# A change to a kernel

A Trainium2 kernel in raw Bass. Each change is traced through the code before it is run; then its result is given, and at the end why.

## The inputs

The reference program's inputs, by name, type and shape:

~~~text
L0_attn_x: float32 [1, 4096, 256]
L0_attn_Wq: float32 [256, 256]
L0_attn_bq: float32 [256]
L0_attn_Wk: float32 [256, 256]
L0_attn_bk: float32 [256]
L0_attn_Wv: float32 [256, 256]
L0_attn_bv: float32 [256]
L0_attn_Wo: float32 [256, 256]
L0_attn_bo: float32 [256]
L0_ffn_w1_w: float32 [1024, 256]
L0_ffn_w1_s: float32 [1024]
L0_ffn_w2_w: float32 [1024, 256]
L0_ffn_w2_s: float32 [1024]
L0_ffn_h1_w: float32 [1024, 1024]
L0_ffn_h1_s: float32 [1024]
L0_ffn_h2_w: float32 [1024, 1024]
L0_ffn_h2_s: float32 [1024]
L0_ffn_w3_w: float32 [256, 1024]
L0_ffn_w3_s: float32 [256]
~~~

## The kernel

This version passes the check below. Parts that the changes do not touch are left out, as marked.

~~~python
import concourse.bass as bass
from concourse import mybir
from contextlib import ExitStack
import numpy as np
F32 = mybir.dt.float32
F32R = mybir.dt.float32r
BF16 = mybir.dt.bfloat16
ACT = mybir.ActivationFunctionType
ALU = mybir.AluOpType
AX = mybir.AxisListType
P = 128
T = 4096
D = 256
DH = D // P
HEADS = 16
HD = D // HEADS
CH = 512
NCH = T // CH
TPC = CH // P
NT = T // P
QUAD = 4
NQUAD = HEADS // QUAD
F = 1024
FK = F // P
VW = HD + 1
VROW = HEADS * VW + (32 - VW)
PARTS = 3
TERMS = [(0, 0), (0, 1), (1, 0), (1, 1), (0, 2), (2, 0)]
SROWS = HD * len(TERMS)
TURN = -1
TURN_LAG = 4
SLACK = 28 * CH
FIRST_EARLY = 3
FIRST_AHEAD = 4
RING_R = 4
RING_K = 3
RING_P = 4
MASKED = -1e30
EPS = 1e-5
def project(nc, io, qp_d, kp_d, v_d, front):
    UNITS = 2 * DH
    NU = UNITS * NCH
    BUFS = 3
    SLOTS = 4
    with ExitStack() as ctx:
        def sb(name, shape, dt=F32):
            return ctx.enter_context(nc.sbuf_tensor("pr_" + name, shape, dt))
        def sem(name):
            return ctx.enter_context(nc.semaphore("pr_" + name))
        w = [sb(f"w{a}", [P, DH, D]) for a in "qkv"]
        turn = sb("turn", [P, P])
        bias = sb("bias", [P, UNITS])
        bv = sb("bv", [P, D])
        xt = sb("xt", [P, BUFS, DH, CH])
        cos = sb("cos", [P, BUFS, CH])
        sin = sb("sin", [P, BUFS, CH])
        lin = sb("lin", [P, 3, CH])
        t1 = sb("t1", [P, 2, CH])
        t2 = sb("t2", [P, 2, CH])
        full = sb("full", [P, 2, CH])
        rest = sb("rest", [P, 2, CH])
        parts = sb("parts", [P, SLOTS, PARTS, CH], BF16)
        vals = sb("vals", [P, 2, 2, HEADS, VW])
        main_ps = [ctx.enter_context(nc.psum_tensor(f"pr_main{i}", [P, CH], F32)) for i in range(3)]
        rot_ps = [ctx.enter_context(nc.psum_tensor(f"pr_rot{i}", [P, CH], F32)) for i in range(2)]
        v_ps = [ctx.enter_context(nc.psum_tensor(f"pr_v{i}", [P, 2, D], F32)) for i in range(2)]
        w_loaded = [sem(f"w{a}_loaded") for a in "qkv"]
        turn_loaded = sem("turn_loaded")
        bias_loaded = sem("bias_loaded")
        bv_loaded = sem("bv_loaded")
        bias_ready = sem("bias_ready")
        x_loaded = [sem(f"x_loaded{u}") for u in range(BUFS)]
        cos_loaded = [sem(f"cos_loaded{u}") for u in range(BUFS)]
        sin_loaded = [sem(f"sin_loaded{u}") for u in range(BUFS)]
        v_ones = sem("v_ones")
        main_ready = sem("main_ready")
        lin_ready = sem("lin_ready")
        rot_ready = sem("rot_ready")
        t1_ready = sem("t1_ready")
        t2_ready = sem("t2_ready")
        full_ready = sem("full_ready")
        hi_ready = sem("hi_ready")
        rest_ready = sem("rest_ready")
        mid_ready = sem("mid_ready")
        parts_ready = sem("parts_ready")
        parts_stored = [sem(f"parts_stored{s}") for s in range(SLOTS)]
        v_ready = sem("v_ready")
        v_taken = sem("v_taken")
        v_stored = [sem(f"v_stored{s}") for s in range(2)]
        block = ctx.enter_context(nc.Block())
        def load_weight(queue, i, name):
            queue.dma_start(w[i][:, :, :], io[name].rearrange("(c p) o -> p c o", p=P)).then_inc(w_loaded[i], 16)
        @block.tensor
        def _(pe):
            def main(g):
                n, m = divmod(g, UNITS)
                if m == 0:
                    pe.wait_ge(x_loaded[n % BUFS], 16 * (n // BUFS + 1))
                if n == 0 and m % DH == 0:
                    pe.wait_ge(w_loaded[m // DH], 16)
                if g >= 3:
                    pe.wait_ge(lin_ready, g - 2)
                cols = slice((m % DH) * P, (m % DH + 1) * P)
                for c in range(DH):
                    last = nc.tensor.matmul(main_ps[g % 3][:, :], w[m // DH][:, c, cols], xt[:, n % BUFS, c, :],
                                            start=(c == 0), stop=(c == DH - 1))
                last.then_inc(main_ready, 1)
            def rotate(g):
                if g == 0:
                    pe.wait_ge(turn_loaded, 16)
                if g >= 2:
                    pe.wait_ge(t2_ready, g - 1)
                pe.wait_ge(lin_ready, g + 1)
                nc.tensor.matmul(rot_ps[g % 2][:, :], turn[:, :], lin[:, g % 3, :], start=True, stop=True).then_inc(rot_ready, 1)
            def values(n, i):
                if n == 0 and i == 0:
                    pe.wait_ge(w_loaded[2], 16)
                if n > 0:
                    pe.wait_ge(v_taken, 2 * (n - 1) + i + 1)
                for j in range(2):
                    tile = slice((2 * i + j) * P, (2 * i + j + 1) * P)
                    for c in range(DH):
                        last = nc.tensor.matmul(v_ps[i][:, j, :], xt[:, n % BUFS, c, tile], w[2][:, c, :],
                                                start=(c == 0), stop=(c == DH - 1))
                last.then_inc(v_ready, 1)
            main(0)
            for g in range(NU):
                if g + 1 < NU:
                    main(g + 1)
                rotate(g)
                if g % 2 == 1:
                    values(g // UNITS, g % UNITS // 2)
        @block.scalar
        def _(act):
            def load(n):
                u = n % BUFS
                act.dma_start(xt[:, u, :, :], io["xT"][n]).then_inc(x_loaded[u], 16)
                act.dma_start(cos[:, u, :], io["cos"][n]).then_inc(cos_loaded[u], 16)
                act.dma_start(sin[:, u, :], io["sin"][n]).then_inc(sin_loaded[u], 16)
            def linear(g):
                m = g % UNITS
                act.wait_ge(main_ready, g + 1)
                if g >= 3:
                    act.wait_ge(rot_ready, g - 2)
                    act.wait_ge(t1_ready, g - 2)
                nc.scalar.activation(lin[:, g % 3, :], main_ps[g % 3][:, :], ACT.Identity, bias=bias[:, m:m + 1],
                                     scale=HD ** -0.5 if m < DH else 1.0).then_inc(lin_ready, 1)
            load_weight(act, 0, "WqT")
            act.dma_start(bias[:, :], io["bias"]).then_inc(bias_loaded, 16)
            for n in range(BUFS):
                load(n)
            act.wait_ge(bias_ready, 1)
            linear(0)
            for g in range(NU + 1):
                if g + 1 < NU:
                    linear(g + 1)
                if g < NU:
                    act.wait_ge(full_ready, g + 1)
                    if g >= SLOTS:
                        act.wait_ge(parts_stored[g % SLOTS], 16 * PARTS * (g // SLOTS))
                    nc.scalar.activation(parts[:, g % SLOTS, 0, :], full[:, g % 2, :], ACT.Copy).then_inc(hi_ready, 1)
                if g >= 1:
                    act.wait_ge(rest_ready, g)
                    nc.scalar.activation(parts[:, (g - 1) % SLOTS, 1, :], rest[:, (g - 1) % 2, :], ACT.Copy
                                         ).then_inc(mid_ready, 1)
                n, m = divmod(g, UNITS)
                if m == 1 and 1 <= n and n - 1 + BUFS < NCH:
                    act.wait_ge(v_ready, 2 * n)
                    act.wait_ge(t1_ready, UNITS * n)
                    act.wait_ge(t2_ready, UNITS * n)
                    load(n - 1 + BUFS)
                if m == 3 and 2 <= n < 2 + FIRST_EARLY:
                    for slot in range(SLOTS):
                        act.wait_ge(parts_stored[slot], 16 * PARTS * (n - 1))
                    front.load_first(act, qp_d, kp_d, n - 2)
        @block.gpsimd
        def _(pool):
            nc.gpsimd.memset(vals[:, :, :, :, :], 1.0).then_inc(v_ones, 1)
            nc.gpsimd.memset(front.vq[:, NT * QUAD * VW:], 0.0).then_inc(front.pad_ready, 1)
            for g in range(NU):
                n, m = divmod(g, UNITS)
                if m == 0:
                    pool.wait_ge(cos_loaded[n % BUFS], 16 * (n // BUFS + 1))
                pool.wait_ge(lin_ready, g + 1)
                if g >= 2:
                    pool.wait_ge(full_ready, g - 1)
                nc.gpsimd.tensor_tensor(t1[:, g % 2, :], lin[:, g % 3, :], cos[:, n % BUFS, :], ALU.mult
                                        ).then_inc(t1_ready, 1)
        @block.vector
        def _(dve):
            dve.wait_ge(bias_loaded, 16)
            nc.vector.tensor_scalar(bias[:, 0:DH], bias[:, 0:DH], HD ** -0.5, None, ALU.mult).then_inc(bias_ready, 1)
            for g in range(NU + 2):
                n, m = divmod(g, UNITS)
                if g < NU:
                    if m == 0:
                        dve.wait_ge(sin_loaded[n % BUFS], 16 * (n // BUFS + 1))
                    dve.wait_ge(rot_ready, g + 1)
                    nc.vector.tensor_tensor(t2[:, g % 2, :], rot_ps[g % 2][:, :], sin[:, n % BUFS, :], ALU.mult
                                            ).then_inc(t2_ready, 1)
                if 1 <= g <= NU:
                    dve.wait_ge(hi_ready, g)
                    if g >= 3:
                        dve.wait_ge(parts_ready, g - 2)
                    nc.vector.tensor_tensor(rest[:, (g - 1) % 2, :], full[:, (g - 1) % 2, :], parts[:, (g - 1) % SLOTS, 0, :],
                                            ALU.subtract).then_inc(rest_ready, 1)
                if g < NU:
                    dve.wait_ge(t1_ready, g + 1)
                    dve.wait_ge(t2_ready, g + 1)
                    nc.vector.tensor_tensor(full[:, g % 2, :], t1[:, g % 2, :], t2[:, g % 2, :], ALU.add
                                            ).then_inc(full_ready, 1)
                if 2 <= g:
                    dve.wait_ge(mid_ready, g - 1)
                    nc.vector.tensor_tensor(parts[:, (g - 2) % SLOTS, 2, :], rest[:, (g - 2) % 2, :],
                                            parts[:, (g - 2) % SLOTS, 1, :], ALU.subtract).then_inc(parts_ready, 1)
                if g < NU and m % 2 == 1:
                    i = m // 2
                    if g == 1:
                        dve.wait_ge(v_ones, 1)
                        dve.wait_ge(bv_loaded, 16)
                    dve.wait_ge(v_ready, 2 * n + i + 1)
                    if n > 0:
                        dve.wait_ge(v_stored[i], 32 * n)
                    for j in range(2):
                        last = nc.vector.tensor_tensor(
                            vals[:, i, j, :, 0:HD], v_ps[i][:, j, :].rearrange("p (h d) -> p h d", d=HD),
                            bv[:, :].rearrange("p (h d) -> p h d", d=HD), ALU.add)
                    last.then_inc(v_taken, 1)
        @block.sync
        def _(sp):
            sp.dma_start(turn[:, :], io["turn"]).then_inc(turn_loaded, 16)
            load_weight(sp, 2, "WvT")
            load_weight(sp, 1, "WkT")
            sp.dma_start(bv[:, :], io["bv"].partition_broadcast(P)).then_inc(bv_loaded, 16)
            for dst, src in ((front.ident32, "ident"), (front.mask32, "mask"), (front.causal, "causal")):
                sp.dma_start(dst[:, :], io[src]).then_inc(front.consts_loaded, 16)
            sp.dma_start(front.kst[SROWS:SROWS + PARTS, :, :].rearrange("p h t -> p (h t)").bitcast(F32), io["ones"]).then_inc(front.ones_loaded, 16)
            for g in range(NU):
                n, m = divmod(g, UNITS)
                sp.wait_ge(parts_ready, g + 1)
                for a in range(PARTS):
                    sp.dma_start((qp_d, kp_d)[m // DH][a, (m % DH) * P:(m % DH + 1) * P, n, :], parts[:, g % SLOTS, a, :]
                                 ).then_inc(parts_stored[g % SLOTS], 16)
                if m % 2 == 1:
                    i = m // 2
                    sp.wait_ge(v_taken, 2 * n + i + 1)
                    for j in range(2):
                        sp.dma_start(v_d[:, :, n, 2 * i + j, :].rearrange("q p e -> p q e"),
                                     vals[:, i, j, :, :].rearrange("p (q h) e -> p q (h e)", q=NQUAD)
                                     ).then_inc(v_stored[i], 16)
            for s in range(SLOTS):
                sp.wait_ge(parts_stored[s], 16 * PARTS * NU // SLOTS)
            for i in range(2):
                sp.wait_ge(v_stored[i], 32 * NCH)
def attend_plan():
    blocks = []
# ... lines 257 to 268 left out
def row_width(c, i, s):
    return CH if s < c else (i + 1) * P
def key_start(c, j):
    return max(0, j * P - c * CH)
def rows_before_keys(blocks, rows, groups):
    turn_at = {n: r for r, (n, i, _, _) in enumerate(rows) if i == TURN}
    size = [QUAD * TPC * (c * CH + (TPC + 1) * P // 2) for _, c in blocks]
    total = sum(size)
    before, r, row_cols, key_cols, start = [], 0, 0, 0, 0
    for n, j in groups:
        c = blocks[n][1]
        for h in range(QUAD):
            if (j, h) == (0, 0):
                start = key_cols
            rise = size[n + 1] if n + 1 < NQUAD * NCH else 0
            lead = size[n] + (key_cols - start) * (rise - size[n]) // size[n]
            if blocks[n][0] not in (0, NQUAD - 1):
                lead = max(size)
            goal = min(total, key_cols + lead + SLACK)
            while r < len(rows) and (row_cols < goal or rows[r][1] == TURN):
                m, i, _, s = rows[r]
                row_cols += 0 if i == TURN else row_width(blocks[m][1], i, s)
                r += 1
            assert r > turn_at[n]
            before.append(r)
            key_cols += CH - key_start(c, j)
    assert r == len(rows)
    return before
def attend(nc, io, qp_d, kp_d, v_d, max_d, o_d, front, prep):
    blocks, rows, groups = attend_plan()
    before = rows_before_keys(blocks, rows, groups)
    NB = len(blocks)
    NG = len(groups)
    last_row = {n: r for r, (n, i, _, _) in enumerate(rows) if i != TURN}
    turn_at = {n: r for r, (n, i, _, _) in enumerate(rows) if i == TURN}
    last_group = {n: g for g, (n, _) in enumerate(groups)}
    out_after = {min(g + 1, NG - 1): n for n, g in last_group.items()}
    diagonal_at = [r for r, (n, i, _, s) in enumerate(rows) if i != TURN and s == blocks[n][1]]
    diagonal = {r: k for k, r in enumerate(diagonal_at)}
    MR = PARTS * QUAD * TPC
    PREP_QUAD = NQUAD - 1
    prep_block = blocks.index((PREP_QUAD, NCH - 1))
    rows_done = min(g for g in range(NG) if before[QUAD * g + QUAD - 1] == len(rows))
    with ExitStack() as ctx:
        def sb(name, shape, dt=F32):
            return ctx.enter_context(nc.sbuf_tensor("at_" + name, shape, dt))
        def sem(name):
            return ctx.enter_context(nc.semaphore("at_" + name))
        qst = [front.qst, sb("q_stack1", [P, NCH, QUAD, CH], BF16)]
        kst = [front.kst, sb("k_stack1", [P, QUAD, T], BF16)]
        vq = [front.vq, sb("values1", [P, NT * QUAD * VW + 32 - VW])]
        probs = sb("probs", [P, RING_P, QUAD, CH])
        outs = sb("outs", [P, 2, CH])
        ident32, mask32, masked = front.ident32, front.mask32, front.masked
# ... lines 323 to 325 left out
        segmax = sb("segmax", [P, 2, QUAD * TPC, NCH])
        negmax = sb("negmax", [P, QUAD * TPC])
        maxrest = sb("maxrest", [P, QUAD * TPC])
        maxparts = sb("maxparts", [P, 2, PARTS, QUAD * TPC], BF16)
        maxrows = sb("maxrows", [MR, 2, P], BF16)
        row_ps = [ctx.enter_context(nc.psum_tensor(f"at_row{i}", [P, CH], F32)) for i in range(RING_R)]
        key_ps = [ctx.enter_context(nc.psum_tensor(f"at_key{i}", [P, CH], F32)) for i in range(RING_K)]
        o_ps = ctx.enter_context(nc.psum_tensor("at_o", [P, CH], F32))
        consts_ready = sem("consts_ready")
        pad_ready = sem("pad_ready")
        ones_loaded = [front.ones_loaded, sem("ones_loaded1")]
        first_loaded = front.first_loaded
        stacks_loaded = [sem(f"stacks_loaded{q}") for q in range(NQUAD)]
        values_loaded = [sem(f"values_loaded{q}") for q in range(NQUAD)]
        rows_ready = sem("rows_ready")
        rows_taken = sem("rows_taken")
        split = sem("split")
        maxparts_ready = sem("maxparts_ready")
        max_spilled = sem("max_spilled")
        max_stored = [sem(f"max_stored{i}") for i in range(4)]
        keys_ready = sem("keys_ready")
        probs_ready = sem("probs_ready")
        probs_used = sem("probs_used")
        out_taken = sem("out_taken")
        out_stored = [sem(f"out_stored{i}") for i in range(2)]
        block = ctx.enter_context(nc.Block())
        @block.gpsimd
        def _(pool):
            def load(u, quad):
                q_v = qp_d.rearrange("a (q h d) n t -> a q d h n t", q=NQUAD, d=HD)
                k_v = kp_d.rearrange("a (q h d) n t -> a q d h (n t)", q=NQUAD, d=HD)
                for r, (qa, ka) in enumerate(TERMS):
                    part = slice(r * HD, (r + 1) * HD)
                    for h in range(QUAD):
                        pool.dma_start(qst[u][part, :, h, :], q_v[qa, quad, :, h]).then_inc(stacks_loaded[quad], 16)
                    pool.dma_start(kst[u][part, :, :], k_v[ka, quad]).then_inc(stacks_loaded[quad], 16)
            def load_values(u, quad):
                pool.dma_start(vq[u][:, 0:NT * QUAD * VW], v_d[quad].rearrange("p n i e -> p (n i e)")
                               ).then_inc(values_loaded[quad], 16)
            load_values(0, 0)
            nc.gpsimd.memset(vq[1][:, NT * QUAD * VW:], 0.0).then_inc(pad_ready, 1)
            pool.wait_ge(first_loaded[NCH - 1], 12 * 16)
            load(1, 1)
            load_values(1, 1)
            for quad in range(2, NQUAD):
                pool.wait_ge(probs_used, last_group[(quad - 1) * NCH - 1] + 1)
                load(quad % 2, quad)
                load_values(quad % 2, quad)
            pool.wait_ge(probs_used, last_group[PREP_QUAD * NCH - 1] + 1)
            prep.fill(pool)
            prep.inverse_root(pool, 0)
        @block.sync
        def _(sp):
            def store_max(n):
                u, c = blocks[n][0] % 2, blocks[n][1]
                sp.wait_ge(rows_taken, turn_at[n] + 1)
                sp.dma_start(max_d[n].rearrange("a (r x) -> (a r) x", x=P), maxrows[:, n % 2, :]).then_inc(max_spilled, 16)
                sp.wait_ge(max_spilled, 16 * (n + 1))
                if n >= 4:
                    sp.wait_ge(max_stored[n % 4], 16 * (n // 4))
                sp.dma_start(qst[u][SROWS:SROWS + PARTS, c, :, :].rearrange("a h t -> a (h t)"), max_d[n]
                             ).then_inc(max_stored[n % 4], 16)
            def store_out(n):
                quad, c = blocks[n]
                sp.wait_ge(out_taken, n + 1)
                for h in range(QUAD):
                    sp.dma_start(o_d[c, :, quad * QUAD + h, :], outs[32 * h:32 * h + VW, n % 2, :]).then_inc(out_stored[n % 2], 16)
            sp.dma_start(kst[1][SROWS:SROWS + PARTS, :, :].rearrange("p h t -> p (h t)").bitcast(F32), io["ones"]).then_inc(ones_loaded[1], 16)
            for c in range(FIRST_EARLY, FIRST_AHEAD):
                front.load_first(sp, qp_d, kp_d, c)
            done = 0
            for g in range(NG):
                for h in range(QUAD):
                    for r in range(done, before[QUAD * g + h]):
                        n, i, _, _ = rows[r]
                        if i == TURN:
                            store_max(n)
                            if n + FIRST_AHEAD < NCH:
                                front.load_first(sp, qp_d, kp_d, n + FIRST_AHEAD)
                    done = before[QUAD * g + h]
                if g in out_after:
                    n = out_after[g]
                    store_out(n)
                    if n == prep_block:
                        prep.load_consts(sp)
                    if n == prep_block + 1:
                        sp.wait_ge(out_stored[prep_block % 2], 16 * QUAD * (prep_block // 2 + 1))
                        prep.load(sp, 0)
                if g == rows_done:
                    prep.spread(sp, 0)
            prep.store_x1(sp, 0)
            for i in range(2):
                sp.wait_ge(out_stored[i], 16 * QUAD * (NB // 2))
        @block.tensor
        def _(pe):
            def row_unit(r):
# ... lines 422 to 469 left out
            for g, (n, j) in enumerate(groups):
# ... lines 471 to 491 left out
                if 0 <= i < TPC:
                    prep.project(pe, 0, i, row_ps[i // 2])
                if i == 12:
                    prep.turn(pe, 0, row_ps)
            values(NG - 1)
        @block.vector
        def _(dve):
            def segment(r):
# ... lines 500 to 547 left out
            for i, (high, low) in enumerate((front.w1, front.w2)):
                dve.wait_ge(prep.w_loaded[i], 16)
                split_weight(dve, high[:, :, :], low[:, :, :], front.w_raw[i][:, :, :], prep.w_split, 2 * i)
                if i == 0:
                    prep.split_x1t(dve, 0, row_ps)
        @block.scalar
        def _(act):
            def take_out(n):
                act.wait_ge(probs_used, last_group[n] + 1)
                if n >= 2:
                    act.wait_ge(out_stored[n % 2], 16 * QUAD * (n // 2))
                nc.scalar.activation(outs[:, n % 2, :], o_ps[:, :], ACT.Copy).then_inc(out_taken, 1)
            for g, (n, j) in enumerate(groups):
                q0 = key_start(blocks[n][1], j)
                if g >= RING_P:
                    act.wait_ge(probs_used, g - RING_P + 1)
                for h in range(QUAD):
                    m = QUAD * g + h
                    act.wait_ge(keys_ready, m + 1)
                    nc.scalar.activation(probs[:, g % RING_P, h, q0:CH], key_ps[m % RING_K][:, q0:CH], ACT.Exp
                                         ).then_inc(probs_ready, 1)
                if g in out_after:
                    take_out(out_after[g])
class Front:
    def __init__(self, nc, ctx):
        W = DH * F
        STACK = NCH * QUAD * CH // 2
        VALUES = (NT * QUAD * VW + 32 - VW + 7) // 8 * 8
        X1T = 2 * DH * CH
        SMALL = 2 * P + 4 * FK + D + 64
        base = -(-nc.sbuf_base // 32) * 32
        ctx.enter_context(nc.sbuf_tensor("fr_words", [P, 2 * STACK + VALUES + 2 * X1T + SMALL], F32))
        def place(name, at, shape, dt=F32):
            return nc.alloc_sbuf_tensor_at("fr_" + name, shape, dt, offset=base + 4 * at)
        def sem(name):
            return ctx.enter_context(nc.semaphore("fr_" + name))
# ... lines 584 to 622 left out
        self.h2_loaded = sem("h2_loaded")
    def load_first(self, queue, qp_d, kp_d, c):
        q_v = qp_d.rearrange("a (q h d) n t -> a q d n h t", q=NQUAD, d=HD)
        k_v = kp_d.rearrange("a (q h d) n t -> a q d n h t", q=NQUAD, d=HD)
        for r, (qa, ka) in enumerate(TERMS):
            part = slice(r * HD, (r + 1) * HD)
            queue.dma_start(self.qst[part, c, :, :], q_v[qa, 0, :, c]).then_inc(self.first_loaded[c], 16)
            queue.dma_start(self.kst[part, :, c * CH:(c + 1) * CH], k_v[ka, 0, :, c]).then_inc(self.first_loaded[c], 16)
def split_weight(dve, high, low, raw, split, done):
    dve.tensor_copy(high, raw).then_inc(split, 1)
    dve.wait_ge(split, done + 1)
    dve.tensor_tensor(low, raw, high.bitcast(F32), ALU.subtract).then_inc(split, 1)
class Prepare:
    def __init__(self, nc, ctx, io, front, o_d, x1_d, den_d):
        def sem(name):
            return ctx.enter_context(nc.semaphore("pp_" + name))
        self.nc, self.io, self.front = nc, io, front
        self.o_d, self.x1_d, self.den_d = o_d, x1_d, den_d
        self.den = ctx.enter_context(nc.sbuf_tensor("pp_den", [P, 2, HEADS * CH // P], F32))
        self.filled = sem("filled")
# ... lines 643 to 645 left out
        self.o_loaded = [sem(f"o_loaded{u}") for u in range(2)]
        self.x_loaded = [sem(f"x_loaded{u}") for u in range(2)]
        self.den_loaded = [sem(f"den_loaded{u}") for u in range(2)]
        self.den_ready = sem("den_ready")
# ... lines 650 to 663 left out
        front = self.front
# ... lines 665 to 667 left out
        front, io = self.front, self.io
# ... lines 669 to 674 left out
    CONSTS = 16 * 5
    COPIES = P // HEADS
    def load(self, queue, n):
        u, c = n % 2, NCH - 1 - n
        queue.dma_start(self.den[:, u, :], self.o_d[c, HD].rearrange("h (a b) -> (h a) b", b=HEADS * CH // P)
                        ).then_inc(self.den_loaded[u], 16)
        queue.dma_start(self.front.o[:, u, :, :], self.o_d[c, 0:HD].rearrange("(a e) h t -> (e h) a t", a=DH)
                        ).then_inc(self.o_loaded[u], 16)
        queue.dma_start(self.front.x[:, u, :, :], self.io["x"].rearrange("(n i p) d -> n p i d", i=TPC, p=P)[c]
                        ).then_inc(self.x_loaded[u], 16)
    def spread(self, queue, n):
        queue.wait_ge(self.den_ready, n + 1)
# ... lines 687 to 693 left out
    def store_x1(self, queue, n):
        queue.wait_ge(self.x1_ready, TPC * (n + 1))
        queue.dma_start(self.x1_d[n], self.front.x1[:, :, :]).then_inc(self.x1_stored, 16)
    def inverse_root(self, pool, n):
        pool.wait_ge(self.var_ready, n + 1)
        self.nc.gpsimd.tensor_tensor(self.front.rstd[:, :], self.front.var[:, :], self.front.power[:, :], ALU.pow
                                     ).then_inc(self.rstd_ready, 1)
    def project(self, pe, n, i, bank):
        tile = slice(i * P, (i + 1) * P)
        pe.wait_ge(self.y_ready, DH * (n + 1))
        for a in range(DH):
            last = self.nc.tensor.matmul(bank[:, (i % 2) * D:(i % 2 + 1) * D], self.front.o[:, n % 2, a, tile],
                                         self.front.wo[:, a, :], start=(a == 0), stop=(a == DH - 1))
        if i % 2:
            last.then_inc(self.proj_ready, 1)
# ... lines 709 to 725 left out
    NORM = 4
    def norm(self, dve, n, banks):
        nc, front, u = self.nc, self.front, n % 2
        x1, stats, mv = front.x1, front.stats, front.mv
        dve.wait_ge(self.x_loaded[u], 16 * (n // 2 + 1))
        if n > 0:
            dve.wait_ge(self.x1_stored, 16 * n)
# ... lines 733 to 738 left out
        dve.wait_ge(self.step, n * self.NORM + 1)
        nc.vector.tensor_tensor(x1[:, :, :], x1[:, :, :], front.x[:, u, :, :], ALU.add).then_inc(self.step, 1)
        dve.wait_ge(self.step, n * self.NORM + 2)
        for i in range(TPC):
            last = nc.vector.bn_stats(stats[:, i, :], x1[:, i, :])
        last.then_inc(self.step, 1)
        dve.wait_ge(self.step, n * self.NORM + 3)
        dve.sem_inc(self.stats_passed, 1)
        for i in range(TPC):
            last = nc.vector.bn_aggr(mv[:, i, :], stats[:, i, :])
        last.then_inc(self.step, 1)
        dve.wait_ge(self.step, n * self.NORM + 4)
        nc.vector.tensor_scalar(front.var[:, :], mv[:, :, 1], EPS, None, ALU.add).then_inc(self.var_ready, 1)
        dve.wait_ge(self.rstd_ready, n + 1)
        for i in range(TPC):
            nc.vector.tensor_scalar(x1[:, i, :], x1[:, i, :], mv[:, i, 0:1], front.rstd[:, i:i + 1],
                                    ALU.subtract, ALU.mult).then_inc(self.x1_ready, 1)
    def split_x1t(self, dve, n, banks):
        x1t = self.front.x1t[n % 2]
        for c in range(DH):
            dve.wait_ge(self.turned, n * DH + (c + 1))
            self.nc.vector.tensor_copy(x1t[:, 0, c, :], banks[c][:, :]).then_inc(self.x1t_high, 1)
            dve.wait_ge(self.x1t_high, n * DH + (c + 1))
            self.nc.vector.tensor_tensor(x1t[:, 1, c, :], banks[c][:, :], x1t[:, 0, c, :].bitcast(F32), ALU.subtract
                                         ).then_inc(self.x1t_ready, 1)
def widen(nc, io, h2_d, front, prep):
    with ExitStack() as ctx:
        def sb(name, shape, dt=F32):
            return ctx.enter_context(nc.sbuf_tensor("wi_" + name, shape, dt))
        def sem(name):
            return ctx.enter_context(nc.semaphore("wi_" + name))
        h1w_at = -(-nc.sbuf_base // 32) * 32
        sb("h1w", [P, 2, FK, F])
        h1w = [nc.alloc_sbuf_tensor_at(f"wi_h1w_{a}", [P, FK, F], F32R, offset=h1w_at + 4 * k * FK * F) for k, a in enumerate("hl")]
        h1w_raw = nc.alloc_sbuf_tensor_at("wi_h1w_raw", [P, FK, F], F32, offset=h1w_at + 4 * FK * F)
        silu = sb("silu", [P, 2, CH])
        gated = sb("gated", [P, 2, CH])
        h1 = [sb(f"h1_{a}", [P, FK, CH], F32R) for a in "hl"]
        h2 = sb("h2", [P, 2, CH])
        fb = [ctx.enter_context(nc.psum_tensor(f"wi_f{i}", [P, CH], F32)) for i in range(4)]
        pb = [ctx.enter_context(nc.psum_tensor(f"wi_p{i}", [P, CH], F32)) for i in range(2)]
        h1w_loaded = [sem(f"h1w_loaded{k}") for k in range(FK)]
        h1w_split = sem("h1w_split")
        pair_ready = sem("pair_ready")
        silu_ready = sem("silu_ready")
        pair_taken = sem("pair_taken")
        h1_high = sem("h1_high")
        h1_ready = sem("h1_ready")
        hid_ready = sem("hid_ready")
        hid_taken = sem("hid_taken")
        h2_stored = [sem(f"h2_stored{s}") for s in range(2)]
        block = ctx.enter_context(nc.Block())
        @block.gpsimd
        def _(pool):
            for n in range(1, NCH):
                prep.inverse_root(pool, n)
        @block.sync
        def _(sp):
            for k in range(FK):
                sp.dma_start(h1w_raw[:, :, k * P:(k + 1) * P],
                             io["h1T"].rearrange("(c p) f -> p c f", p=P)[:, :, k * P:(k + 1) * P]).then_inc(h1w_loaded[k], 16)
                if k == 1:
                    prep.load(sp, 1)
            for n in range(NCH):
                if n + 1 < NCH:
                    prep.spread(sp, n + 1)
                if n + 2 < NCH:
                    prep.load(sp, n + 2)
                if n == NCH - 1:
                    sp.wait_ge(prep.turned, DH * NCH)
                    sp.wait_ge(prep.x1_stored, 16 * NCH)
                    for c in range(FK):
                        sp.dma_start(front.h2w_raw[:, c, :], io["h2T"][c * P:(c + 1) * P, :]).then_inc(front.h2w_loaded, 16)
                    for s in range(2):
                        sp.wait_ge(h2_stored[s], 16 * FK // 2)
                    for b in range(2):
                        sp.dma_start(front.h2f[b][:, :, :], h2_d[0][:, b * FK // 2:(b + 1) * FK // 2, :]).then_inc(front.h2_loaded, 16)
                for k in range(FK):
                    if k == FK - 1 and n + 1 < NCH:
                        prep.store_x1(sp, n + 1)
                    sp.wait_ge(hid_taken, n * FK + k + 1)
                    sp.dma_start(h2_d[n, :, k, :], h2[:, k % 2, :]).then_inc(h2_stored[k % 2], 16)
            for s in range(2):
                sp.wait_ge(h2_stored[s], 16 * NCH * FK // 2)
            sp.wait_ge(prep.x1_stored, 16 * NCH)
        @block.tensor
        def _(pe):
            def product(bank, w, moving, count, cols, made=None, before=0):
                m = 0
                for c in range(count):
                    if made is not None:
                        pe.wait_ge(made, before + c + 1)
                    for a, b in ((0, 0), (0, 1), (1, 0)):
                        last = nc.tensor.matmul(bank[:, :], w[a][:, c, cols], moving(b, c),
                                                start=(m == 0), stop=(m == 3 * count - 1))
                        m += 1
                return last
            for n in range(NCH):
                x1t = front.x1t[n % 2]
                pe.wait_ge(prep.x1t_ready, DH * (n + 1))
                for k in range(FK):
                    cols = slice(k * P, (k + 1) * P)
                    if k >= 2:
                        pe.wait_ge(pair_taken, n * FK + k - 1)
                    elif n > 0:
                        pe.wait_ge(hid_taken, (n - 1) * FK + 6 + 2 * k)
                    product(fb[2 * (k % 2)], front.w1, lambda b, c: x1t[:, b, c, :], DH, cols)
                    product(fb[2 * (k % 2) + 1], front.w2, lambda b, c: x1t[:, b, c, :], DH, cols).then_inc(pair_ready, 1)
                for k in range(FK):
                    if n + 1 < NCH and k == 4:
                        pe.wait_ge(prep.x1t_ready, DH * (n + 1))
                        for i in range(TPC):
                            prep.project(pe, n + 1, i, pb[i // 2])
                    if n + 1 < NCH and k == 7:
                        prep.turn(pe, n + 1, pb)
                    if n == 0:
                        pe.wait_ge(h1w_split, 2 * (k + 1))
                    if k < 4:
                        pe.wait_ge(pair_taken, n * FK + 7 + k // 2)
                    else:
                        pe.wait_ge(hid_taken, n * FK + k - 3)
                    product(fb[k % 4], h1w, lambda b, c: h1[b][:, c, :], FK, slice(k * P, (k + 1) * P),
                            h1_ready if k == 0 else None, FK * n).then_inc(hid_ready, 1)
        @block.scalar
        def _(act):
            act.wait_ge(prep.consts_loaded, prep.CONSTS)
            for n in range(NCH):
                for k in range(FK):
                    act.wait_ge(pair_ready, n * FK + (k + 1))
                    nc.scalar.activation(silu[:, k % 2, :], fb[2 * (k % 2)][:, :], ACT.Silu, scale=front.s1[:, k:k + 1]
                                         ).then_inc(silu_ready, 1)
                for k in range(FK):
                    act.wait_ge(hid_ready, n * FK + (k + 1))
                    if n * FK + k >= 2:
                        act.wait_ge(h2_stored[k % 2], 16 * (n * FK // 2 + k // 2))
                    nc.scalar.activation(h2[:, k % 2, :], fb[k % 4][:, :], ACT.Gelu, scale=front.hs[:, k:k + 1]
                                         ).then_inc(hid_taken, 1)
        @block.vector
        def _(dve):
            def split_h1w(k):
                cols = slice(k * P, (k + 1) * P)
                dve.wait_ge(h1w_loaded[k], 16)
                split_weight(dve, h1w[0][:, :, cols], h1w[1][:, :, cols], h1w_raw[:, :, cols], h1w_split, 2 * k)
            for n in range(NCH):
                for k in range(FK):
                    if n + 1 < NCH and k == 4:
                        prep.invert_den(dve, n + 1)
                    dve.wait_ge(silu_ready, n * FK + (k + 1))
                    nc.vector.scalar_tensor_tensor(out=gated[:, k % 2, :], in0=fb[2 * (k % 2) + 1][:, :],
                                                   scalar=front.s2[:, k:k + 1], in1=silu[:, k % 2, :],
                                                   op0=ALU.mult, op1=ALU.mult).then_inc(pair_taken, 1)
                    dve.wait_ge(pair_taken, n * FK + (k + 1))
                    nc.vector.tensor_copy(h1[0][:, k, :], gated[:, k % 2, :]).then_inc(h1_high, 1)
                    dve.wait_ge(h1_high, n * FK + (k + 1))
                    nc.vector.tensor_tensor(h1[1][:, k, :], gated[:, k % 2, :], h1[0][:, k, :].bitcast(F32), ALU.subtract
                                            ).then_inc(h1_ready, 1)
                    if n == 0 and k in (3, 5):
                        split_h1w((k - 3) // 2)
                if n == 0:
                    for k in range(2, FK):
                        split_h1w(k)
                if n + 1 < NCH:
                    prep.scale(dve, n + 1)
                    prep.norm(dve, n + 1, pb)
                    prep.split_x1t(dve, n + 1, pb)
                else:
                    dve.wait_ge(pair_ready, NCH * FK)
                    dve.wait_ge(front.h2w_loaded, FK * 16)
                    for c in range(FK):
                        split_weight(dve, front.h2w_high[:, c, :], front.h2w_low[:, c, :], front.h2w_raw[:, c, :],
                                     front.h2w_split, 2 * c)
def narrow(nc, io, x1_d, h2_d, out, front):
    with ExitStack() as ctx:
        def sb(name, shape, dt=F32):
            return ctx.enter_context(nc.sbuf_tensor("na_" + name, shape, dt))
        def sem(name):
            return ctx.enter_context(nc.semaphore("na_" + name))
        h2w = [front.h2w_high, front.h2w_low]
        w3_at = -(-nc.sbuf_base // 32) * 32
        sb("w3", [P, 2, FK, D])
        w3 = [nc.alloc_sbuf_tensor_at(f"na_w3_{a}", [P, FK, D], F32R, offset=w3_at + 4 * k * FK * D) for k, a in enumerate("hl")]
        w3_raw = nc.alloc_sbuf_tensor_at("na_w3_raw", [P, FK, D], F32, offset=w3_at + 4 * FK * D)
        hs = sb("hs", [P, FK])
        s3 = sb("s3", [P, D])
        h2f = [front.h2f, [sb(f"h2f_{b}", [P, FK // 2, CH]) for b in range(2)]]
        h2 = [sb(f"h2_{a}", [P, FK, CH], F32R) for a in "hl"]
        h3f = sb("h3f", [P, 2, CH])
        h3 = [sb(f"h3_{a}", [P, FK, CH], F32R) for a in "hl"]
        x1 = sb("x1", [P, TPC, D])
        y = sb("y", [P, TPC, D])
        stats = sb("stats", [P, TPC, 6])
        mv = sb("mv", [P, TPC, 2])
        var = sb("var", [P, TPC])
        power = sb("power", [P, TPC])
        rstd = sb("rstd", [P, TPC])
        hb = [ctx.enter_context(nc.psum_tensor(f"na_h{i}", [P, CH], F32)) for i in range(4)]
        yb = [ctx.enter_context(nc.psum_tensor(f"na_y{i}", [P, CH], F32)) for i in range(2)]
        consts_loaded = sem("consts_loaded")
        w3_loaded = sem("w3_loaded")
        weight_split = sem("weight_split")
        power_ready = sem("power_ready")
        h2_loaded = [sem(f"h2_loaded{u}") for u in range(2)]
        x1_loaded = sem("x1_loaded")
        h2_high = sem("h2_high")
        h2_ready = sem("h2_ready")
        hid_ready = sem("hid_ready")
        hid_taken = sem("hid_taken")
        h3_high = sem("h3_high")
        h3_ready = sem("h3_ready")
        y_ready = sem("y_ready")
        y_scaled = sem("y_scaled")
        step = sem("step")
        stats_passed = sem("stats_passed")
        var_ready = sem("var_ready")
        rstd_ready = sem("rstd_ready")
        out_ready = sem("out_ready")
        out_stored = sem("out_stored")
        NORM = 3
        block = ctx.enter_context(nc.Block())
        def chunks(engine, body):
            with engine.Fori(0, NCH // 2 - 1) as it:
                for u in range(2):
                    body(it * 2 + u, u, True, True)
            body(NCH - 2, 0, True, False)
            body(NCH - 1, 1, False, False)
        def h2_count(m, u):
            return (m + (2 - u)) * 16
        @block.gpsimd
        def _(pool):
            nc.gpsimd.memset(power[:, :], -0.5).then_inc(power_ready, 1)
            pool.wait_ge(power_ready, 1)
            with pool.Fori(0, NCH) as n:
                pool.wait_ge(var_ready, n + 1)
                nc.gpsimd.tensor_tensor(rstd[:, :], var[:, :], power[:, :], ALU.pow).then_inc(rstd_ready, 1)
        @block.sync
        def _(sp):
            sp.dma_start(hs[:, :], io["hs2"]).then_inc(consts_loaded, 16)
            sp.dma_start(s3[:, :], io["s3"].partition_broadcast(P)).then_inc(consts_loaded, 16)
            def load_h2(n, u):
                for b in range(2):
                    sp.dma_start(h2f[u][b][:, :, :], h2_d[n][:, b * FK // 2:(b + 1) * FK // 2, :]).then_inc(h2_loaded[u], 16)
            sp.wait_ge(front.h2_loaded, 32)
            sp.sem_inc(h2_loaded[0], 32)
            load_h2(1, 1)
            sp.dma_start(x1[:, :, :], x1_d[0]).then_inc(x1_loaded, 16)
            sp.sem_inc(out_stored, 16)
            for n in range(NCH):
                if n + 2 < NCH:
                    sp.wait_ge(h2_ready, n * FK + FK)
                    load_h2(n + 2, n % 2)
                if n + 1 < NCH:
                    sp.wait_ge(y_scaled, n + 1)
                    sp.dma_start(x1[:, :, :], x1_d[n + 1]).then_inc(x1_loaded, 16)
                sp.wait_ge(out_ready, n * TPC + TPC)
                sp.dma_start(out.rearrange("(n i p) d -> n p i d", i=TPC, p=P)[NCH - 1 - n], y[:, :, :]).then_inc(out_stored, 16)
            sp.wait_ge(out_stored, 16 * (NCH + 1))
        @block.tensor
        def _(pe):
            pe.wait_ge(front.h2w_split, 2 * FK)
            pe.sem_inc(y_ready, 2)
            pe.sem_inc(hid_ready, FK)
            def body(n, u, prepare, fetch):
                for k in range(FK):
                    pe.wait_ge(hid_taken, n * FK + (k + 1))
                    cols = slice(k * P, (k + 1) * P)
                    m = 0
                    for c in range(FK):
                        if k == 0:
                            pe.wait_ge(h2_ready, n * FK + (c + 1))
                        for a, b in ((0, 0), (0, 1), (1, 0)):
                            last = nc.tensor.matmul(hb[k % 4][:, :], h2w[a][:, c, cols], h2[b][:, c, :],
                                                    start=(m == 0), stop=(m == 3 * FK - 1))
                            m += 1
                    last.then_inc(hid_ready, 1)
                pe.wait_ge(weight_split, 2)
                for i in range(TPC):
                    tile = slice(i * P, (i + 1) * P)
                    m = 0
                    for c in range(FK):
                        if i == 0:
                            pe.wait_ge(h3_ready, n * FK + (c + 1 + 2))
                        for a, b in ((0, 0), (0, 1), (1, 0)):
                            last = nc.tensor.matmul(yb[i // 2][:, (i % 2) * D:(i % 2 + 1) * D], h3[b][:, c, tile],
                                                    w3[a][:, c, :], start=(m == 0), stop=(m == 3 * FK - 1))
                            m += 1
                    if i % 2:
                        last.then_inc(y_ready, 1)
            chunks(pe, body)
        @block.scalar
        def _(act):
            act.dma_start(w3_raw[:, :, :], io["w3T"].rearrange("(c p) o -> p c o", p=P)).then_inc(w3_loaded, 16)
            act.sem_inc(hid_taken, 4)
            act.wait_ge(consts_loaded, 32)
            def body(n, u, prepare, fetch):
                for k in range(FK):
                    act.wait_ge(hid_ready, n * FK + (k + 1 + FK))
                    act.wait_ge(h3_ready, n * FK + (k + 1))
                    nc.scalar.activation(h3f[:, k % 2, :], hb[k % 4][:, :], ACT.Gelu, scale=hs[:, k:k + 1]
                                         ).then_inc(hid_taken, 1)
            chunks(act, body)
        @block.vector
        def _(dve):
            dve.sem_inc(h3_ready, 2)
            def split_h2(m, u):
                dve.wait_ge(h2_loaded[u], h2_count(m, u))
                dve.wait_ge(hid_ready, m * FK + FK)
                for k in range(FK):
                    nc.vector.tensor_copy(h2[0][:, k, :], h2f[u][k // 4][:, k % 4, :]).then_inc(h2_high, 1)
                    dve.wait_ge(h2_high, m * FK + (k + 1))
                    nc.vector.tensor_tensor(h2[1][:, k, :], h2f[u][k // 4][:, k % 4, :], h2[0][:, k, :].bitcast(F32),
                                            ALU.subtract).then_inc(h2_ready, 1)
            def body(n, u, prepare, fetch):
                dve.wait_ge(y_ready, n * 2 + 2)
                for k in range(FK):
                    dve.wait_ge(hid_taken, n * FK + (k + 1 + 4))
                    nc.vector.tensor_copy(h3[0][:, k, :], h3f[:, k % 2, :]).then_inc(h3_high, 1)
                    dve.wait_ge(h3_high, n * FK + (k + 1))
                    nc.vector.tensor_tensor(h3[1][:, k, :], h3f[:, k % 2, :], h3[0][:, k, :].bitcast(F32),
                                            ALU.subtract).then_inc(h3_ready, 1)
                if prepare:
                    split_h2(n + 1, 1 - u)
                dve.wait_ge(x1_loaded, n * 16 + 16)
                dve.wait_ge(out_stored, n * 16 + 16)
                for i in range(TPC):
                    if i % 2 == 0:
                        dve.wait_ge(y_ready, n * 2 + (i // 2 + 1 + 2))
                    last = nc.vector.tensor_tensor(y[:, i, :], yb[i // 2][:, (i % 2) * D:(i % 2 + 1) * D], s3[:, :],
                                                   ALU.mult)
                last.then_inc(step, 1)
                dve.wait_ge(step, n * NORM + 1)
                nc.vector.tensor_tensor(y[:, :, :], y[:, :, :], x1[:, :, :], ALU.add).then_inc(y_scaled, 1)
                dve.wait_ge(y_scaled, n + 1)
                for i in range(TPC):
                    last = nc.vector.bn_stats(stats[:, i, :], y[:, i, :])
                last.then_inc(step, 1)
                dve.wait_ge(step, n * NORM + 2)
                dve.sem_inc(stats_passed, 1)
                for i in range(TPC):
                    last = nc.vector.bn_aggr(mv[:, i, :], stats[:, i, :])
                last.then_inc(step, 1)
                dve.wait_ge(step, n * NORM + 3)
                nc.vector.tensor_scalar(var[:, :], mv[:, :, 1], EPS, None, ALU.add).then_inc(var_ready, 1)
                dve.wait_ge(rstd_ready, n + 1)
                for i in range(TPC):
                    nc.vector.tensor_scalar(y[:, i, :], y[:, i, :], mv[:, i, 0:1], rstd[:, i:i + 1],
                                            ALU.subtract, ALU.mult).then_inc(out_ready, 1)
            split_h2(0, 0)
            dve.wait_ge(consts_loaded, 32)
            dve.wait_ge(w3_loaded, 16)
            split_weight(dve, w3[0][:, :, :], w3[1][:, :, :], w3_raw[:, :, :], weight_split, 0)
            chunks(dve, body)
_SHAPES = {
    "x": [T, D], "xT": [NCH, P, DH, CH], "cos": [NCH, P, CH], "sin": [NCH, P, CH],
    "WqT": [D, D], "WkT": [D, D], "WvT": [D, D], "WoT": [D, D],
    "bias": [P, 2 * DH], "turn": [P, P], "bv": [D], "bo": [D],
    "ident": [P, P], "mask": [P, P], "causal": [P, CH], "ones": [PARTS, QUAD * T // 2],
    "w1T": [D, F], "w2T": [D, F], "h1T": [F, F], "h2T": [F, F], "w3T": [F, D],
    "s1": [P, FK], "s2": [P, FK], "hs1": [P, FK], "hs2": [P, FK], "s3": [D],
}
def build(nc, io, out):
    qp_d = nc.dram_tensor("q_parts", [PARTS, D, NCH, CH], BF16, kind="Internal").ap()
    kp_d = nc.dram_tensor("k_parts", [PARTS, D, NCH, CH], BF16, kind="Internal").ap()
    v_d = nc.dram_tensor("values", [NQUAD, P, NCH, TPC, QUAD * VW], F32, kind="Internal").ap()
    max_d = nc.dram_tensor("maxima", [NQUAD * NCH, PARTS, QUAD * CH], BF16, kind="Internal").ap()
    o_d = nc.dram_tensor("outputs", [NCH, VW, HEADS, CH], F32, kind="Internal").ap()
    x1_d = nc.dram_tensor("x1", [NCH, P, TPC, D], F32, kind="Internal").ap()
    h2_d = nc.dram_tensor("hidden2", [NCH, P, FK, CH], F32, kind="Internal").ap()
    den_d = nc.dram_tensor("denominators", [NCH, HEADS, CH], F32, kind="Internal").ap()
    with ExitStack() as ctx:
        front = Front(nc, ctx)
        prep = Prepare(nc, ctx, io, front, o_d, x1_d, den_d)
        project(nc, io, qp_d, kp_d, v_d, front)
        attend(nc, io, qp_d, kp_d, v_d, max_d, o_d, front, prep)
        widen(nc, io, h2_d, front, prep)
        narrow(nc, io, x1_d, h2_d, out, front)
def shape_constants():
    theta = np.float32(2500.0) ** (np.float32(-2.0) * np.arange(HD // 2, dtype=np.float32) / np.float32(HD))
    angle = np.arange(1, T + 1, dtype=np.float32)[None, :] * np.tile(theta, P // (HD // 2))[:, None]
    tables = {k: f(angle).astype(np.float32).reshape(P, NCH, CH).transpose(1, 0, 2)
              for k, f in (("cos", np.cos), ("sin", np.sin))}
    p = np.arange(P)
    one = np.array([0x3F803F80], np.uint32).view(np.float32)[0]
    turn = np.zeros((P, P), np.float32)
    turn[p ^ (HD // 2), p] = np.where(p % HD < HD // 2, -1.0, 1.0)
    return dict(
        tables,
        turn=turn,
        ones=np.full((PARTS, QUAD * T // 2), one, np.float32),
        ident=np.eye(P, dtype=np.float32),
        causal=np.where(np.arange(CH)[None, :] - (CH - P) > p[:, None], MASKED, 0.0).astype(np.float32),
        mask=np.where(p[:, None] > p[None, :], MASKED, 0.0).astype(np.float32),
    )
def kernel(**inputs):
    import concourse.bacc as bacc
    from concourse.bass_utils import run_bass_kernel_spmd
    a = {k: np.asarray(v) for k, v in inputs.items()}
    x = a["L0_attn_x"].reshape(T, D)
    def columns(v):
        return v.reshape(-1, P).T
    arrays = dict(
        shape_constants(),
        x=x,
        xT=x.reshape(NCH, CH, DH, P).transpose(0, 3, 2, 1),
        bias=np.concatenate([columns(v) for v in (a["L0_attn_bq"], a["L0_attn_bk"])], axis=1),
        bv=a["L0_attn_bv"], bo=a["L0_attn_bo"],
# ... lines 1144 to 1150 left out
    io = {k: nc.dram_tensor("in_" + k, s, F32, kind="ExternalInput").ap() for k, s in _SHAPES.items()}
    out = nc.dram_tensor("out", [T, D], F32, kind="ExternalOutput").ap()
# ... lines 1153 to 1156 left out
~~~

## The check

Each version is built for the chip and then run in the instruction-level simulator with its race detector on. The run must end, and the outputs must be finite and agree with the reference within bounds. A version can fail by a data race, a semaphore race, a deadlock, NaN or inf, wrong values, a read of memory that it has not written, or a refusal by the build. The simulator fills memory that was never written with NaN and refuses most reads of bytes that still belong to an earlier tile. The race detector takes semaphore waits and drains, with what follows from them, as order. Queue order serves between TensorE's matmuls and transposes, except in the row-tile case below; on another engine it does not order a compute instruction's write after an earlier compute instruction's read, whatever the distance. It also counts as data races, when nothing orders them, two engines on one PSUM bank and 32-partition quadrant, reads included; two matmuls from different row tiles of one tiling mode into one bank and quadrant; and two Pool instructions in which different Q7 cores both read or both write the same 16 partitions, the cores being counted from each operand's start partition. A wait on an engine's compute instruction covers its earlier compute instructions. Most reads of SBUF or PSUM bytes last written under another tensor's name are refused, padding included.

## Change 1, to the kernel above

~~~diff
--- before.py
+++ after.py
@@ -37,7 +37,7 @@
 RING_P = 4
 MASKED = -1e30
 EPS = 1e-5
-def project(nc, io, qp_d, kp_d, v_d, front):
+def project(nc, block, io, qp_d, kp_d, v_d, front):
     UNITS = 2 * DH
     NU = UNITS * NCH
     BUFS = 3
@@ -87,7 +87,6 @@
         v_ready = sem("v_ready")
         v_taken = sem("v_taken")
         v_stored = [sem(f"v_stored{s}") for s in range(2)]
-        block = ctx.enter_context(nc.Block())
         def load_weight(queue, i, name):
             queue.dma_start(w[i][:, :, :], io[name].rearrange("(c p) o -> p c o", p=P)).then_inc(w_loaded[i], 16)
         @block.tensor
@@ -294,7 +293,7 @@
             key_cols += CH - key_start(c, j)
     assert r == len(rows)
     return before
-def attend(nc, io, qp_d, kp_d, v_d, max_d, o_d, front, prep):
+def attend(nc, block, io, qp_d, kp_d, v_d, max_d, o_d, front, prep):
     blocks, rows, groups = attend_plan()
     before = rows_before_keys(blocks, rows, groups)
     NB = len(blocks)
@@ -348,7 +347,6 @@
         probs_used = sem("probs_used")
         out_taken = sem("out_taken")
         out_stored = [sem(f"out_stored{i}") for i in range(2)]
-        block = ctx.enter_context(nc.Block())
         @block.gpsimd
         def _(pool):
             def load(u, quad):
@@ -761,7 +759,7 @@
             dve.wait_ge(self.x1t_high, n * DH + (c + 1))
             self.nc.vector.tensor_tensor(x1t[:, 1, c, :], banks[c][:, :], x1t[:, 0, c, :].bitcast(F32), ALU.subtract
                                          ).then_inc(self.x1t_ready, 1)
-def widen(nc, io, h2_d, front, prep):
+def widen(nc, block, io, h2_d, front, prep):
     with ExitStack() as ctx:
         def sb(name, shape, dt=F32):
             return ctx.enter_context(nc.sbuf_tensor("wi_" + name, shape, dt))
@@ -787,7 +785,6 @@
         hid_ready = sem("hid_ready")
         hid_taken = sem("hid_taken")
         h2_stored = [sem(f"h2_stored{s}") for s in range(2)]
-        block = ctx.enter_context(nc.Block())
         @block.gpsimd
         def _(pool):
             for n in range(1, NCH):
@@ -907,7 +904,7 @@
                     for c in range(FK):
                         split_weight(dve, front.h2w_high[:, c, :], front.h2w_low[:, c, :], front.h2w_raw[:, c, :],
                                      front.h2w_split, 2 * c)
-def narrow(nc, io, x1_d, h2_d, out, front):
+def narrow(nc, block, io, x1_d, h2_d, out, front):
     with ExitStack() as ctx:
         def sb(name, shape, dt=F32):
             return ctx.enter_context(nc.sbuf_tensor("na_" + name, shape, dt))
@@ -954,7 +951,6 @@
         out_ready = sem("out_ready")
         out_stored = sem("out_stored")
         NORM = 3
-        block = ctx.enter_context(nc.Block())
         def chunks(engine, body):
             with engine.Fori(0, NCH // 2 - 1) as it:
                 for u in range(2):
@@ -1106,11 +1102,12 @@
     den_d = nc.dram_tensor("denominators", [NCH, HEADS, CH], F32, kind="Internal").ap()
     with ExitStack() as ctx:
         front = Front(nc, ctx)
+        block = ctx.enter_context(nc.Block())
         prep = Prepare(nc, ctx, io, front, o_d, x1_d, den_d)
-        project(nc, io, qp_d, kp_d, v_d, front)
-        attend(nc, io, qp_d, kp_d, v_d, max_d, o_d, front, prep)
-        widen(nc, io, h2_d, front, prep)
-        narrow(nc, io, x1_d, h2_d, out, front)
+        project(nc, block, io, qp_d, kp_d, v_d, front)
+        attend(nc, block, io, qp_d, kp_d, v_d, max_d, o_d, front, prep)
+        widen(nc, block, io, h2_d, front, prep)
+        narrow(nc, block, io, x1_d, h2_d, out, front)
 def shape_constants():
     theta = np.float32(2500.0) ** (np.float32(-2.0) * np.arange(HD // 2, dtype=np.float32) / np.float32(HD))
     angle = np.arange(1, T + 1, dtype=np.float32)[None, :] * np.tile(theta, P // (HD // 2))[:, None]
~~~

### Trace

1. The diff, hunk by hunk.
- `project`, `attend`, `widen` and `narrow` take a `block` argument. This alters signatures only.
- Each loses its own `block = ctx.enter_context(nc.Block())`. Four block entries and four exits go.
- `build` enters one `nc.Block()` after `Front(nc, ctx)` and before `Prepare(...)`, and passes it to all four phases.
- No buffer, shape, index, wait or increment is edited. The per-phase `ExitStack` contexts stay, so each phase still gives back its `pr_`, `at_`, `wi_` and `na_` tensors, PSUM tensors and semaphores at its end.

2. What went with the removed lines. In the old form the exit of `project`'s block stood between the last `project` instruction and the first `attend` instruction on every engine. Whatever ordering that boundary gave is gone. An engine now runs from the end of its `project` stream into its `attend` stream. By the Trainium skill's architecture overview, each engine has its own instruction stream and they synchronize only through semaphores. So every hand-over between phases from one engine to another needs a wait in the code, direct or through other engines. Each engine is checked for one.

3. SP, project to attend. It ends with `sp.wait_ge(parts_stored[s], 16 * PARTS * NU // SLOTS)`: NU = 4*8 = 32, so 16*3*32/4 = 384 for each slot, and `v_stored[i]` at 32*8 = 256. Its first `attend` DMA writes `kst[1][96:99]`. SBUF layout after `Front` and `pp_den`, with alignment ignored: `pr_w*` 6144 bytes, `turn` 512, `bias` 16, `bv` 1024, `xt` 12288, `cos` 6144, `sin` 6144, ending at 32272. `lin` goes to 38416, `t1` to 42512, `t2` to 46608, `full` to 50704, `rest` to 54800, `parts` to 67088, `vals` to 71440. `at_q_stack1` is 32768 bytes, and `at_k_stack1` covers 32768 to 65536, over `lin`, `t1`, `t2`, `full`, `rest` and most of `parts`. Is this write early? Full `parts_stored` implies `parts_ready` 32, hence `mid_ready`, `full_ready`, `t2_ready`, `rot_ready` and `t1_ready` at 32. Readers of `lin` and `parts` have finished. This one closes through those final waits on SP.

4. ACT, project to attend. In `project` it issues `load_first` for c = 0, 1, 2 under `parts_stored[slot]` waits of 48*(n-1). At n = 2 that is 48, which is block 0 with all four units stored. Those early loads were already ordered by semaphore. In `attend`, ACT begins with `keys_ready` for m = 0, which needs PE. The Exp writes `probs`, whose bytes start after `values1`, about 65536 + 8764 = 74300, beyond `vals`. No overlap with project tensors there.

5. Pool, project to attend. The last project trip is g = 31: `pool.wait_ge(lin_ready, 32)`, `pool.wait_ge(full_ready, 30)`, then the `t1` product. After it, with no wait, comes `load_values(0, 0)`: `pool.dma_start(vq[u][:, 0:NT * QUAD * VW], v_d[quad]...)`. It reads all of `v_d[0]`, n = 0 to 7 and i = 0 to 3.
Who writes `v_d[0, :, 7, 2:4, :]`? SP at g = 31, with n = 7, m = 3, i = 1: `sp.wait_ge(v_taken, 2 * n + i + 1)` = 16, then two DMAs incrementing `v_stored[1]`. `v_taken` 16 needs DVE to add `bv` after `v_ready` 16, and PE gives `v_ready` 16 only in `values(7, 1)`, after `rotate(31)`, which itself waits `lin_ready` 32.

6. Is there any chain from those stores to Pool? Pool's waits in `project` are `cos_loaded`, `lin_ready` and `full_ready`. None follows `v_stored`, and `full_ready` 30 precedes the last `v_taken` on DVE. `values_loaded[0]` is incremented by the load itself, so it orders only later consumers. `parts_stored` and `v_stored` are waited on by SP or ACT, never by Pool. No line closes this question.
Timing makes it concrete: Pool can issue the load once `lin_ready` is 32 and `full_ready` is 30, while the last value matmuls, the DVE add and two stores are still to come. The read of `v_d[0]` and the write of its final tiles are unordered in DRAM. Being on different issuing queues gives nothing: the Trainium skill's DMA page says a DMA reading what an earlier one wrote needs the issuing engine to wait on the first's completion semaphore.

7. Destination side of the same load: `front.vq` is in `fr_words`, outside the `pr_` area. The memset of its tail at the start of project touches words 2176 on, while the load writes words 0 to 2175. Disjoint.
The next Pool instruction, `memset(vq[1][:, NT*QUAD*VW:])`, starts at 65536 + 8704 = 74240, past `vals`' end at 71440. With alignment left out that seems disjoint also. Then `pool.wait_ge(first_loaded[NCH - 1], 12 * 16)` holds `load(1, 1)` until SP has passed its project waits, so that load is ordered.

8. PSUM at the same boundary. `project` used 3 + 2 + 2 banks; `attend` uses 4 row banks, 3 key banks and one output. In allocation order row bank 3 falls on `pr_rot0`, and key banks 0, 1 and 2 on `pr_rot1`, `pr_v0` and `pr_v1`. PE's last `values(7, 1)` waits on `v_taken` for n = 6, not on the DVE read of `v_ps[1]` for n = 7. So is the first key matmul into those banks held back? `row_unit`, `key_unit` and `values` in attend are left out, so only a possible conflict stands here.

9. Semaphores. Project's are returned when its stack closes while the shared block is open, and `attend` asks for new ones. Whether numbers repeat, and whether a clear is issued and by which engine, is not shown. If they repeat, stale counts or unordered clears could add a semaphore race. This rests on unseen behaviour and ranks below step 6. Several engine functions registered on one block is likewise a builder matter that no printed line forbids.

10. Attend to widen. SP writes `h1w_raw` after `prep.store_x1(sp, 0)` and the `out_stored` waits, which follow the last group. Widen's Pool part waits on `var_ready`. These look held.

11. Widen to narrow. ACT's `w3_raw` DMA overlays `wi_h1w` and follows its wait for `hid_ready` 64, so PE has finished reading. Pool's `memset(power)` lands near byte 111792, beyond `wi_h2`'s end of about 110592. Narrow SP comes after all `h2_stored`. No second certain fault is found there.

12. Weighing. The strongest fault is Pool's bare `load_values(0, 0)` at the head of `attend`, reading `v_d[0]` with nothing ordering it after SP's last value stores. It holds on every schedule, since no chain exists. Wrong or unwritten data could follow from the same access, but the missing order is the primary fault. PSUM conflicts and semaphore reuse come behind as possibilities. The version is expected to fail by a data race, unless the block construct does something unseen.

Verdict before the run: it fails with a data race (chance of passing: 6 in 100).

### Result

The version failed with a data race.

~~~text
RaceCondition: Single-core race (core 0)
READ(values) without proper synchronization with prior op WRITE(values) that updates pr_v_stored0 to 208, but this READ only waited on pr_v_stored0 >= 192. Both are SDMA packets (numbered per (queue, engine) ring, over the whole run, in the order their producers registered them): prior is packets on HWDGE queue of SP (qSPDynamicHW) engines 0,1,2,3,4,5,6,7,8,9,10,11,12,13,14,15 (#110 on engine 0); current is packets on SWDGE queue 0 (qPoolDynamic) engines 0,1,2,3,4,5,6,7,8,9,10,11,12,13,14,15 (#0 on engine 0): different DMA queues, and nothing but a waited semaphore orders packets across queues [cut]
Prior Instruction I-1384 :  SP DMACopy wait:S[pr_v_taken]>=13 out=[dt.float32@values_set+1632:[[2176, 128], [278528, 4], [1, 68]]] in=[dt.float32@pr_vals_set:[[1088, 128], [68, 4], [1, 68]]] queue=qSPDynamicHW mode=Copy oob_is_err=True cce_op=AluOpType.bypass single_packet=False ant_dge_precooked=True  update:S[pr_v_stored0]+=16
Current Instruction I-1427 :  PL DMACopy out=[dt.float32@fr_values_51_set:[[2191, 128], [1, 2176]]] in=[dt.float32@values_set:[[2176, 128], [1, 2176]]] queue=qPoolDynamic mode=Copy oob_is_err=True cce_op=AluOpType.bypass single_packet=False ant_dge_precooked=False  update:S[at_values_loaded0]+=16
Prior Instruction Traceback:
  File
~~~

## Trying a fix

Steps 5 and 6 found it: I-1384 raises `pr_v_stored0` to 208, while Pool's I-1427 knows only 192. The message is cut at the traceback. Pool needs SP's final store waits, and PE likewise (step 8). Also unordered: `front.w2`'s split before `widen`, and semaphore reuse (step 9).

~~~diff
--- before.py
+++ after.py
@@ -47,5 +47,5 @@
             return ctx.enter_context(nc.sbuf_tensor("pr_" + name, shape, dt))
         def sem(name):
-            return ctx.enter_context(nc.semaphore("pr_" + name))
+            return front.held.enter_context(nc.semaphore("pr_" + name))
         w = [sb(f"w{a}", [P, DH, D]) for a in "qkv"]
         turn = sb("turn", [P, P])
@@ -88,4 +88,5 @@
         v_taken = sem("v_taken")
         v_stored = [sem(f"v_stored{s}") for s in range(2)]
+        front.projected = sem("projected")
         def load_weight(queue, i, name):
             queue.dma_start(w[i][:, :, :], io[name].rearrange("(c p) o -> p c o", p=P)).then_inc(w_loaded[i], 16)
@@ -252,4 +253,5 @@
             for i in range(2):
                 sp.wait_ge(v_stored[i], 32 * NCH)
+            sp.sem_inc(front.projected, 1)
 def attend_plan():
     blocks = []
@@ -313,5 +315,5 @@
             return ctx.enter_context(nc.sbuf_tensor("at_" + name, shape, dt))
         def sem(name):
-            return ctx.enter_context(nc.semaphore("at_" + name))
+            return front.held.enter_context(nc.semaphore("at_" + name))
         qst = [front.qst, sb("q_stack1", [P, NCH, QUAD, CH], BF16)]
         kst = [front.kst, sb("k_stack1", [P, QUAD, T], BF16)]
@@ -361,4 +363,5 @@
                 pool.dma_start(vq[u][:, 0:NT * QUAD * VW], v_d[quad].rearrange("p n i e -> p (n i e)")
                                ).then_inc(values_loaded[quad], 16)
+            pool.wait_ge(front.projected, 1)
             load_values(0, 0)
             nc.gpsimd.memset(vq[1][:, NT * QUAD * VW:], 0.0).then_inc(pad_ready, 1)
@@ -413,8 +416,10 @@
                     prep.spread(sp, 0)
             prep.store_x1(sp, 0)
+            sp.wait_ge(prep.w_split, 4)
             for i in range(2):
                 sp.wait_ge(out_stored[i], 16 * QUAD * (NB // 2))
         @block.tensor
         def _(pe):
+            pe.wait_ge(front.projected, 1)
             def row_unit(r):
                 n, i, h, s = rows[r]
@@ -765,5 +770,5 @@
             return ctx.enter_context(nc.sbuf_tensor("wi_" + name, shape, dt))
         def sem(name):
-            return ctx.enter_context(nc.semaphore("wi_" + name))
+            return front.held.enter_context(nc.semaphore("wi_" + name))
         h1w_at = -(-nc.sbuf_base // 32) * 32
         sb("h1w", [P, 2, FK, F])
@@ -831,4 +836,5 @@
                         m += 1
                 return last
+            pe.wait_ge(prep.w_split, 4)
             for n in range(NCH):
                 x1t = front.x1t[n % 2]
@@ -910,5 +916,5 @@
             return ctx.enter_context(nc.sbuf_tensor("na_" + name, shape, dt))
         def sem(name):
-            return ctx.enter_context(nc.semaphore("na_" + name))
+            return front.held.enter_context(nc.semaphore("na_" + name))
         h2w = [front.h2w_high, front.h2w_low]
         w3_at = -(-nc.sbuf_base // 32) * 32
@@ -1103,6 +1109,7 @@
     with ExitStack() as ctx:
         front = Front(nc, ctx)
+        front.held = ctx.enter_context(ExitStack())
+        prep = Prepare(nc, ctx, io, front, o_d, x1_d, den_d)
         block = ctx.enter_context(nc.Block())
-        prep = Prepare(nc, ctx, io, front, o_d, x1_d, den_d)
         project(nc, block, io, qp_d, kp_d, v_d, front)
         attend(nc, block, io, qp_d, kp_d, v_d, max_d, o_d, front, prep)
~~~

SP raises `projected` only after all `parts_stored` and `v_stored` counts, so Pool's load and PE's first PSUM writes follow every project access. `w_split` reaches 4 when both weights are split, before `widen` reads `front.w2`. Holding all semaphores until the block ends prevents reuse, and likely stays within the 256 on the core, of which some are reserved. Left-out lines of `attend` may still hide another dependence on a removed boundary, so the pass is likely but not sure. Chance of passing: 70 in 100.

The patched version passed the check.

The pass, not run on a chip, confirms that `front.projected` cures the race. PE now also waits for every `parts_stored` and `v_stored` store, which is more than its PSUM banks need: those need only the last reads of the banks. Semaphore reuse, stated as fact, and PE's missing orders guess at unseen builder behaviour or left-out lines; no run tested those hunks alone. The try gives no reason for SP's own wait on `prep.w_split`, and no printed line shows what it guards. "follow every project access" is too wide: `consts_loaded`, `ones_loaded` and `first_loaded` DMAs are not among SP's closing waits.

## Why change 1 failed

Across DMA queues only a waited semaphore orders packets: so the message, and the Trainium skill's DMA page asks for a wait on the first DMA's completion. In the starting kernel the boundary between the two blocks, after SP's closing `v_stored` waits at 256, came before the load. A chip would be at risk too: the read could fetch value tiles not yet stored.

The trace in hindsight. Steps 5 and 6 decided it. The reported pair is an earlier store, n = 6, i = 0, than the n = 7 one traced.

Step 6 is false at "None follows `v_stored`": `full_ready` 30, made at g = 29, follows DVE's `v_stored[0]` wait at 192 (g = 25). It is also false at "waited on by SP or ACT": SP and DVE wait on `v_stored`, and ACT waits on `parts_stored` alone. That chain stops short of the store, so the finding stands.

Step 2's "Each engine is checked for one" is not kept: no step follows DVE's stream from `project` into `attend`.

Step 8's PSUM doubt rested on left-out lines and step 9's semaphore reuse on builder behaviour. The patched version guards both, so its pass settles neither.

Step 10's "look held" missed `front.w2`: DVE splits it after `split_x1t`, while PE's printed wait in `widen`, `x1t_ready`, is already met by then. Whether a left-out wait covers it is not shown.

To carry over. When separate blocks are merged into one, look at each access of the new phase, by DMA or by an engine, that touches bytes the previous phase wrote, that overwrites bytes it read, or that meets another engine in one PSUM bank and quadrant. Check that something orders it after that earlier access has completed, and follow indirect waits to the exact count they guarantee.
